# A change to a kernel

A Trainium2 kernel in Tile. Each change is traced through the code before it is run; then its result is given, and at the end why.

## The inputs

From the reference program:

~~~python
kernel_name = 'mk_gps_d2_gnn_r32_2c89e6'
~~~

The reference program's inputs, by name, type and shape:

~~~text
x: float32 [3125, 256]
src: int32 [53125]
dst: int32 [53125]
edge_type_64: int32 [53125]
edge_weight: float32 [53125]
L0_gnn_W: float32 [256, 256]
L0_gnn_b: float32 [256]
L0_mix_W_qkv: float32 [256, 768]
L0_mix_b_qkv: float32 [768]
L0_mix_W_out: float32 [256, 256]
L0_mix_b_out: float32 [256]
L0_ffn_router_w: float32 [32, 256]
L0_ffn_router_b: float32 [32]
L0_ffn_W1: float32 [32, 256, 64]
L0_ffn_b1: float32 [32, 64]
L0_ffn_W2: float32 [32, 64, 256]
L0_ffn_b2: float32 [32, 256]
L1_gnn_query_emb: float32 [256]
L1_gnn_Wq: float32 [256, 256]
L1_gnn_bq: float32 [256]
L1_gnn_Wk: float32 [256, 256]
L1_gnn_bk: float32 [256]
L1_gnn_Wv: float32 [256, 256]
L1_gnn_bv: float32 [256]
L1_gnn_rel_w: float32 [64, 64]
L1_gnn_Wo: float32 [256, 256]
L1_gnn_bo: float32 [256]
L1_gnn_gamma: float32 [256]
L1_gnn_beta: float32 [256]
L1_mix_W_qkv: float32 [256, 384]
L1_mix_W_out: float32 [128, 256]
L1_mix_b_out: float32 [256]
L1_ffn_W_gat: float32 [256, 16]
L1_ffn_att_src: float32 [4, 4]
L1_ffn_att_dst: float32 [4, 4]
L1_ffn_b_gat: float32 [16]
L1_ffn_ln_gamma: float32 [16]
L1_ffn_ln_beta: float32 [16]
L1_ffn_W1: float32 [4, 256, 512]
L1_ffn_b1: float32 [4, 512]
L1_ffn_W2: float32 [4, 512, 256]
L1_ffn_b2: float32 [4, 256]
L1_ffn_edge_index: int32 [2, 32768]
~~~

## The kernel

This version passes the check below. Parts that the changes do not touch are left out, as marked.

~~~python
import math
from contextlib import ExitStack
import numpy as np
import concourse.bacc as bacc
import concourse.bass as bass
import concourse.tile as tile
from concourse import mybir
from concourse.bass_utils import run_bass_kernel_spmd
from concourse.masks import make_identity
F32 = mybir.dt.float32
BF16 = mybir.dt.bfloat16
I32 = mybir.dt.int32
AF = mybir.ActivationFunctionType
OP = mybir.AluOpType
AX = mybir.AxisListType
PSUM = bass.MemoryType.PSUM
DRAM = bass.MemoryType.DRAM
P = 128
N = 3125
D = 256
KB = D // P
NT = 25
NP = NT * P
# ... lines 24 to 26 left out
C = 416
# ... lines 28 to 39 left out
SLOTS = [38, 25, 23, 22, 21, 20, 20, 19, 19, 18, 18, 17, 17, 17, 16, 16, 15, 15, 15, 14, 13, 13, 12, 11, 10]
SLOTS2 = [36, 23, 21, 20, 19, 18, 17, 17, 16, 15, 15, 14, 13, 13, 12, 10] + [0] * 9
GS = 40
# ... lines 43 to 47 left out
class Net:
    def __init__(self, ctx, tc, ins, out):
        self.tc, self.nc, self.a, self.out = tc, tc.nc, ins, out
        nc = self.nc
        self.const = const = ctx.enter_context(tc.tile_pool(name="const", bufs=1))
        self.dram = ctx.enter_context(tc.tile_pool(name="dram", bufs=1, space=DRAM))
        self.xs = const.tile([P, NT, D], F32, name="xs")
# ... lines 55 to 61 left out
        self.ident = const.tile([P, P], F32, name="ident")
# ... lines 63 to 65 left out
        self.iota = const.tile([P, P], F32, name="iota")
        nc.gpsimd.iota(self.iota, pattern=[[1, P]], base=0, channel_multiplier=0,
                       allow_small_or_imprecise_dtypes=True)
        self.iotap = const.tile([P, 1], F32, name="iotap")
        nc.gpsimd.iota(self.iotap, pattern=[[0, 1]], base=0, channel_multiplier=1,
                       allow_small_or_imprecise_dtypes=True)
        self.before = const.tile([P, P], F32, name="before")
        nc.vector.tensor_scalar(self.before, self.iota, self.iotap, None, op0=OP.is_lt)
# ... lines 74 to 89 left out
    def layernorm(self, work, src, dst, rstd=None):
# ... lines 91 to 123 left out
        self.dst = const.tile([P, C], I32, name="dst")
# ... lines 125 to 130 left out
        self.first = const.tile([P, C], F32, name="first")
# ... lines 132 to 144 left out
        nc.vector.tensor_scalar(first, cnt, 0.0, None, op0=OP.is_equal)
    def layer0(self):
# ... lines 147 to 149 left out
        agg = self.tables("agg", D)
        with ExitStack() as ctx:
# ... lines 152 to 173 left out
                    py = ps.tile([P, D], F32, name="py")
# ... lines 175 to 180 left out
                    pw = ps.tile([P, D], F32, name="py")
# ... lines 182 to 185 left out
                pw = ps.tile([P, D], F32, name="py")
                self.mm_rows(pw[0:1], b_v.unsqueeze(2), w_o, b_o)
                nc.scalar.copy(b_vo, pw[0:1])
            with tc.tile_pool(name="l0_ps2", bufs=1, space=PSUM) as ps, \
# ... lines 190 to 192 left out
                for t in range(NT):
# ... lines 194 to 209 left out
                    nc.scalar.activation(sd[:, 0, :], mv[:, :, 1], AF.Sqrt, bias=self.eps[:, 1:2],
                                         scale=float(D))
# ... lines 212 to 219 left out
                    nc.scalar.activation(k2, pkv[:, 0:D], AF.Square, bias=sd[:, 2, 1:2],
                                         scale=sd[:, 1, 1:2])
# ... lines 222 to 252 left out
                for t in range(NT):
                    po = ps.tile([P, D], F32, name="pq")
# ... lines 255 to 257 left out
            with tc.tile_pool(name="l0_edge", bufs=2) as ep, \
# ... lines 259 to 261 left out
                for b in range(C // CB):
# ... lines 263 to 269 left out
                    for i in range(CB):
# ... lines 271 to 278 left out
                        po = ps.tile([P, D], F32, name="pe")
# ... lines 280 to 282 left out
                        nc.gpsimd.indirect_dma_start(
                            out=agg[c % NTAB][:, :],
                            out_offset=bass.IndirectOffsetOnAxis(ap=self.sidx[:, c:c + 1], axis=0),
# ... lines 286 to 291 left out
    def experts(self):
        tc, nc, a = self.tc, self.nc, self.a
        NE, H = 32, 64
        M = NE * H // P
        with ExitStack() as ctx:
            big = ctx.enter_context(tc.tile_pool(name="ex_big", bufs=1, reuse_waits="tile"))
            work = ctx.enter_context(tc.tile_pool(name="ex_work", bufs=3, reuse_waits="tile"))
# ... lines 299 to 317 left out
            with tc.tile_pool(name="ex_ps1", bufs=2, space=PSUM, reuse_waits="tile") as ps:
# ... lines 319 to 341 left out
            with tc.tile_pool(name="ex_ps2", bufs=3, space=PSUM, reuse_waits="tile") as ps, \
                    tc.tile_pool(name="ex_h", bufs=1, reuse_waits="tile") as hp:
                for n0, w in COLS:
# ... lines 345 to 354 left out
                    for j in range(w // P):
                        t = n0 // P + j
                        po = ps.tile([P, D], F32, name="po")
# ... lines 358 to 377 left out
    def segment_max(self, pool, ps, vals, first, dr, dstf, hi, lo, top):
        nc = self.nc
        for g in range(0, CB, 4):
# ... lines 381 to 403 left out
            got = pool.tile([P, 4, NT, 4], F32, name="sm_got")
# ... lines 405 to 415 left out
    def look_up(self, pool, ps, table, width, hi, ohr, out, g, n=4):
# ... lines 417 to 424 left out
    def layer1(self):
        tc, nc, a = self.tc, self.nc, self.a
        HD, NR = 64, 64
        W = D + 4
        tabs = {n: self.dram.tile([NP, D], F32, name=f"{n}tab") for n in "qkv"}
        acc = self.tables("att", W)
        with ExitStack() as octx:
            keep = octx.enter_context(tc.tile_pool(name="l1_keep", bufs=1))
# ... lines 433 to 437 left out
            with ExitStack() as ctx:
# ... lines 439 to 483 left out
                with tc.tile_pool(name="l1_ps2", bufs=2, space=PSUM) as ps, \
# ... lines 485 to 515 left out
                    for t in range(NT):
                        po = ps.tile([P, D], F32, name="pk")
# ... lines 518 to 556 left out
            with tc.tile_pool(name="l1_edge2", bufs=2) as ep, \
                    tc.tile_pool(name="l1_ps4", bufs=3, space=PSUM) as ps:
                for b in range(C // CB):
# ... lines 560 to 564 left out
                    for g in range(0, CB, 4):
# ... lines 566 to 577 left out
                        for j in range(4):
# ... lines 579 to 586 left out
                            po = ps.tile([P, W], F32, name="po")
# ... lines 588 to 590 left out
                            nc.gpsimd.indirect_dma_start(
                                out=acc[c % NTAB][:, :],
                                out_offset=bass.IndirectOffsetOnAxis(ap=self.sidx[:, c:c + 1], axis=0),
                                in_=o, in_offset=None, compute_op=OP.add)
            with tc.tile_pool(name="l1_out", bufs=3) as work, \
                    tc.tile_pool(name="l1_ps5", bufs=2, space=PSUM) as ps:
                for t in range(NT):
# ... lines 598 to 614 left out
                    po = ps.tile([P, D], F32, name="po")
# ... lines 616 to 622 left out
    def routed(self):
        tc, nc, a = self.tc, self.nc, self.a
        NE, H, W = 4, 512, 20
        M = H // P
        htab = self.dram.tile([NP, W], F32, name="htab")
        with ExitStack() as octx:
            keep = octx.enter_context(tc.tile_pool(name="rt_keep", bufs=1))
            xT = keep.tile([P, KB, NP], F32, name="xT")
            gate = keep.tile([P, NT, NE], F32, name="gate")
# ... lines 632 to 639 left out
            with ExitStack() as ctx:
# ... lines 641 to 648 left out
                first = big.tile([P, C2], F32, name="first")
                w_g = self.load_kb(big, "w_g", a["gat_w"])
                att = big.tile([P, 5, 16], F32, name="att")
# ... lines 652 to 655 left out
                hx = big.tile([P, NT, W], F32, name="hx")
# ... lines 657 to 666 left out
                tmp = big.tile([P, NT, 16], F32, name="tmp")
# ... lines 668 to 696 left out
                own = big.tile([P, NT, W], F32, name="own")
# ... lines 698 to 705 left out
                agg = big.tile([P, NT, W], F32, name="agg")
# ... lines 707 to 749 left out
                nc.scalar.activation(s[:, :, 2], s[:, :, 1], AF.Sqrt, bias=self.eps[:, 0:1],
                                     scale=1.0 / 16)
# ... lines 752 to 755 left out
                sco = big.tile([P, NT, NE], F32, name="sco")
# ... lines 757 to 762 left out
                pick = big.tile([P, 2, NT, NE], F32, name="pick")
# ... lines 764 to 780 left out
            with tc.tile_pool(name="rt_h", bufs=2) as hp, \
                    tc.tile_pool(name="rt_ps4", bufs=3, space=PSUM) as ps:
                for n0, w in COLS:
                    for e in range(NE):
# ... lines 785 to 791 left out
                        for j in range(w // P):
                            t = n0 // P + j
                            po = ps.tile([P, D], F32, name="po")
# ... lines 795 to 806 left out
class Fast(Net):
# ... lines 808 to 829 left out
    def prepare(self, ctx):
        tc, nc, a = self.tc, self.nc, self.a
        keep = ctx.enter_context(tc.tile_pool(name="pr_keep", bufs=1, reuse_waits="tile"))
# ... lines 833 to 838 left out
        self.none = keep.tile([P, NT], I32, name="none")
# ... lines 840 to 848 left out
        with ExitStack() as ctx:
            one = ctx.enter_context(tc.tile_pool(name="pr_one", bufs=1, reuse_waits="tile"))
            work = ctx.enter_context(tc.tile_pool(name="pr_work", bufs=4, reuse_waits="tile"))
            ps = ctx.enter_context(tc.tile_pool(name="pr_ps", bufs=1, space=PSUM, reuse_waits="tile"))
# ... lines 853 to 862 left out
            G = 5
# ... lines 864 to 940 left out
    def ordered(self, one, ps, deg, parts, places=None):
        nc = self.nc
        NJ, G = parts.shape[1], 5
# ... lines 944 to 984 left out
        what = one.tile([P, G, NJ, NT], BF16, name="what")
        placed = ps.tile([P, NJ, NT], F32, name="g2a")
# ... lines 987 to 998 left out
    def sources(self, ctx):
        tc, nc, a = self.tc, self.nc, self.a
        B = 8
        keep = self.lists
# ... lines 1003 to 1005 left out
        self.place2 = keep.tile([P, 2, NT], F32, name="place2")
        self.flag2 = keep.tile([1, 1], I32, name="flag2")
        self.gl = self.dram.tile([NP * GS + E2, 1], I32, name="gl")
        one = ctx.enter_context(tc.tile_pool(name="g2_one", bufs=1, reuse_waits="tile"))
        work = ctx.enter_context(tc.tile_pool(name="g2_work", bufs=2, reuse_waits="tile"))
        ps = ctx.enter_context(tc.tile_pool(name="g2_ps", bufs=1, space=PSUM, reuse_waits="tile"))
        dst = one.tile([P, C2], I32, name="dst2")
# ... lines 1013 to 1015 left out
        nc.gpsimd.iota(other, pattern=[[P, C2]], base=NP * GS, channel_multiplier=1,
                       allow_small_or_imprecise_dtypes=True)
# ... lines 1018 to 1026 left out
        add = one.tile([P, NT, B + 1], F32, name="add2")
# ... lines 1028 to 1032 left out
        for b in range(C2 // B):
# ... lines 1034 to 1076 left out
            got = work.tile([P, B, NT], F32, name="got2", bufs=1)
# ... lines 1078 to 1091 left out
    def source_order(self):
        tc, nc = self.tc, self.nc
        with tc.tile_pool(name="g2_end", bufs=1, reuse_waits="tile") as one,                 tc.tile_pool(name="g2_end_ps", bufs=1, space=PSUM, reuse_waits="tile") as ps:
# ... lines 1095 to 1112 left out
    def source_lists(self, n, to=None):
# ... lines 1114 to 1116 left out
        after = mybir.DependencyInfo(mybir.DependencyClass.NoSync, mybir.DependencyReason.DATA)
        done = self.listed
# ... lines 1119 to 1132 left out
    def neighbours(self):
# ... lines 1134 to 1137 left out
        for t in range(NT):
            if SLOTS2[t]:
                nb = self.lists.tile([P, GS], I32, name=f"nb{t}")
# ... lines 1141 to 1148 left out
        self.windows[t] = ed = self.slotted.tile([P, 3 * SW], I32, name="ed", bufs=3)
# ... lines 1150 to 1152 left out
    def edges_of(self, t):
        nc = self.nc
        S = SLOTS[t]
        ed = self.windows.pop(t)
# ... lines 1157 to 1179 left out
    def relations(self, ctx):
        nc, a = self.nc, self.a
        HD, NR = 64, 64
        keep = ctx.enter_context(self.tc.tile_pool(name="rel_keep", bufs=1, side="right", reuse_waits="tile"))
# ... lines 1184 to 1195 left out
    def selectors(self, pool):
        nc = self.nc
        HD = 64
        S = max(SLOTS) + max(SLOTS) % 2
# ... lines 1200 to 1233 left out
    def summing(self, ep, eps, w_y):
        nc = self.nc
        for t in range(NT):
            S = SLOTS[t]
# ... lines 1238 to 1264 left out
    def first_mixer(self, ctx, q2T, nq, kvo):
        tc, nc, a = self.tc, self.nc, self.a
        big = ctx.enter_context(tc.tile_pool(name="mx_big", bufs=1, reuse_waits="tile"))
        work = ctx.enter_context(tc.tile_pool(name="mx_work", bufs=3, reuse_waits="tile"))
        ps = ctx.enter_context(tc.tile_pool(name="mx_ps", bufs=1, space=PSUM, reuse_waits="tile"))
# ... lines 1270 to 1323 left out
        def squares1(t):
# ... lines 1325 to 1332 left out
            nc.scalar.activation(r[:, 0, :], mv[:, :, 1], AF.Sqrt, bias=self.eps[:, 1:2],
                                 scale=float(D))
            made[t] = pqv, pkv, mv, r
        def squares2(t):
# ... lines 1337 to 1345 left out
            nc.scalar.activation(k2, pkv[:, 0:D], AF.Square, bias=r[:, 2, 1:2],
                                 scale=r[:, 1, 1:2])
# ... lines 1348 to 1396 left out
    def front(self, q2T, qT, kvtab, own):
        tc, nc, a = self.tc, self.nc, self.a
        NE, H = 32, 64
        M = NE * H // P
        with ExitStack() as ctx:
            big = ctx.enter_context(tc.tile_pool(name="l0_big", bufs=1, reuse_waits="tile"))
            ep = ctx.enter_context(tc.tile_pool(name="l0_edge", bufs=2, reuse_waits="tile"))
            eps = ctx.enter_context(tc.tile_pool(name="l0_eps", bufs=1, space=PSUM, reuse_waits="tile"))
# ... lines 1405 to 1416 left out
            fe = ctx.enter_context(tc.tile_pool(name="ff_ex", bufs=1, reuse_waits="tile"))
# ... lines 1418 to 1437 left out
            with ExitStack() as mctx:
                mixer = self.first_mixer(mctx, q2T, nq, kvo)
                step = next(mixer)
                mctx.enter_context(tc.manual_schedule(
                    engines={mybir.EngineType.Activation, mybir.EngineType.DVE, mybir.EngineType.PE}))
                at = 0
                while step is not None:
# ... lines 1445 to 1448 left out
                    step = next(mixer, None)
            fb = ctx.enter_context(tc.tile_pool(name="ff_big", bufs=1, reuse_waits="tile"))
            fw = ctx.enter_context(tc.tile_pool(name="ff_work", bufs=2, reuse_waits="tile"))
            ps = ctx.enter_context(tc.tile_pool(name="ff_ps", bufs=1, space=PSUM, reuse_waits="tile"))
            ctx.enter_context(tc.manual_schedule(
                engines={mybir.EngineType.Activation, mybir.EngineType.DVE, mybir.EngineType.PE}))
# ... lines 1455 to 1488 left out
            def chosen(ts, xT, out):
# ... lines 1490 to 1492 left out
                for j, t in enumerate(ts):
                    cols = slice(j * P, (j + 1) * P)
                    po = ps.tile([P, D], F32, name="ph", bufs=3)
# ... lines 1496 to 1510 left out
                nc.vector.tensor_tensor(oh, lg, mx.unsqueeze(2).to_broadcast([P, w, NE]), op=OP.is_equal)
                nc.vector.tensor_mul(oh, oh, upb)
                nc.vector.tensor_reduce(mx, oh, axis=AX.X, op=OP.min)
                nc.vector.tensor_tensor(oh, upb, mx.unsqueeze(2).to_broadcast([P, w, NE]), op=OP.is_equal)
                yield
# ... lines 1516 to 1518 left out
                for j in range(w):
                    nc.tensor.transpose(pt[:, j, :], oh[:, j, :], self.ident)
# ... lines 1521 to 1523 left out
                yield
            def experts(ts, xT, ohT, offT, more):
                w = len(ts)
                n = w * P
                pos = [ps.tile([P, 2, D], F32, name="po", bufs=2) for _ in range((w + 1) // 2)]
# ... lines 1529 to 1538 left out
                for m in range(M):
# ... lines 1540 to 1542 left out
                    more(0)
# ... lines 1544 to 1550 left out
                    more(1)
                for j, t in enumerate(ts):
                    nc.vector.scalar_tensor_tensor(self.xs[:, t, :], pos[j // 2][:, j % 2], 0.0,
                                                   self.xs[:, t, :], op0=OP.max, op1=OP.add)
# ... lines 1555 to 1557 left out
            def projections(ts):
# ... lines 1559 to 1561 left out
                for j, t in enumerate(ts):
                    xq = fw.tile([P, 2 * D], F32, name="xq")
                    self.layernorm(fw, self.xs[:, t, :], xq[:, D:])
                    cols = slice(j * P, (j + 1) * P)
                    yield
                    self.transpose_to(ps, xq[:, D:], xT[:, :, cols])
                    yield
# ... lines 1569 to 1573 left out
                    yield
                    pqm = ps.tile([P, D + P], F32, name="ph", bufs=3)
                    self.mm_rows(pqm, xT[:, :, cols], w_qm, biases[1])
                    nc.scalar.activation(xq[:, :D], pqm[:, 0:D], AF.Copy, scale=64 ** -0.5)
                    nc.vector.tensor_copy(vm[:, j, :], pqm[:, D:])
                    self.moved = nc.gpsimd.indirect_dma_start(
                        out=kvtab[:, :], in_=kv, in_offset=None,
                        out_offset=bass.IndirectOffsetOnAxis(ap=self.pid[:, t:t + 1], axis=0)).ins
                    nc.sync.dma_start(own[t * P:(t + 1) * P, :], xq)
                    yield
# ... lines 1584 to 1587 left out
                yield
# ... lines 1589 to 1593 left out
                nc.vector.tensor_reduce(m[:, 0:1], pk[:, :r], axis=AX.X, op=OP.max, negate=True)
# ... lines 1595 to 1600 left out
                yield
                pe = ps.tile([P, 4, P], F32, name="pT")
                ekT = fw.tile([P, 4, P], F32, name="h", bufs=4)
                for j in range(len(ts)):
                    nc.tensor.transpose(pe[:rows(ts[j]), j, :], ek[:, j * P:j * P + rows(ts[j])], self.ident)
# ... lines 1606 to 1609 left out
                yield
# ... lines 1611 to 1622 left out
                yield
            def run(steps, n=None):
                while steps and n != 0:
                    if next(steps, self) is self:
                        break
                    n = n and n - 1
            groups = [range(t0, min(t0 + 4, NT)) for t0 in range(0, NT, 4)]
# ... lines 1630 to 1633 left out
            while not ohs:
# ... lines 1635 to 1639 left out
            for i, ts in enumerate(groups):
# ... lines 1641 to 1648 left out
                def more(half):
                    halves[0] += 1
                    slots(1, upto)
                    self.source_lists(1 if tiles[0] < NT else 2, self.moved)
                    if half:
                        run(following, 1)
                        if halves[0] % 8 < 2:
                            run(after, 1)
                    else:
                        run(after, 1)
                    counts()
                experts(ts, xT, *ohs, more)
# ... lines 1661 to 1667 left out
    def layers(self):
        tc, nc, a = self.tc, self.nc, self.a
        HD, NR = 64, 64
        kvtab = self.dram.tile([NP, 2 * D], F32, name="kvtab")
        own = self.dram.tile([NP, 2 * D], F32, name="own")
        self.normed = self.dram.tile([NT, P, KB, P], F32, name="normed")
        with ExitStack() as octx:
            self.slotted = octx.enter_context(tc.tile_pool(name="slotted", bufs=1, reuse_waits="tile"))
            mix = octx.enter_context(tc.tile_pool(name="l1_mix", bufs=1, side="right", reuse_waits="tile"))
# ... lines 1677 to 1683 left out
            with ExitStack() as mctx:
                one = mctx.enter_context(tc.tile_pool(name="l1_q2", bufs=1, side="right", reuse_waits="tile"))
                q2T = one.tile([P, KB, NP], F32, name="q2T")
                self.front(q2T, qT, kvtab, own)
                self.source_order()
                self.source_lists(C2)
                with tc.tile_pool(name="l1_ctx", bufs=1, side="right", reuse_waits="tile") as cp, \
                        tc.tile_pool(name="l1_ps2", bufs=1, space=PSUM, reuse_waits="tile") as ps:
# ... lines 1692 to 1701 left out
                    nc.tensor.transpose(pc, ctx, self.ident)
# ... lines 1703 to 1707 left out
            keep = octx.enter_context(tc.tile_pool(name="l1_keep", bufs=1, reuse_waits="tile"))
# ... lines 1709 to 1712 left out
            with tc.tile_pool(name="l1_edge", bufs=2, reuse_waits="tile") as ep, \
                    tc.tile_pool(name="l1_ps3", bufs=1, space=PSUM, reuse_waits="tile") as ps:
                self.selectors(keep)
                def ready(t):
                    xq = ep.tile([P, 2 * D], F32, name="xq", bufs=3)
                    nc.sync.dma_start(xq, own[t * P:(t + 1) * P, :])
# ... lines 1719 to 1722 left out
                def scores(t, xq, q, typT, ohT):
                    S = SLOTS[t]
                    sc = ep.tile([P, S0, 4], F32, name="sc", bufs=3)
                    groups = []
                    for g in range(0, S, 4):
                        n = min(4, S - g)
                        if g % 8 == 0:
                            rr = self.relation_rows(ps, t, ohT, g)
                            if g + 8 < S:
# ... lines 1732 to 1734 left out
                        groups.append((g, n, kv))
                        for j in range(n):
                            nc.gpsimd.indirect_dma_start(
                                out=kv[:, j, :], out_offset=None, in_=kvtab[:, :],
# ... lines 1739 to 1742 left out
                        nc.vector.tensor_tensor(
                            k4, k4, rr[:, r0:r0 + n].unsqueeze(2).to_broadcast([P, n, 4, HD]), op=OP.add)
                        nc.vector.tensor_mul(k, k, q[:, None, :].to_broadcast([P, n, D]))
                        nc.vector.tensor_reduce(sc[:, g:g + n, :], k4, axis=AX.X, op=OP.add)
                    s4 = sc[:, :S].rearrange("p s h -> p h s")
                    nc.vector.tensor_tensor(s4, s4, self.voids[t][:, None, :].to_broadcast([P, 4, S]),
                                            op=OP.add)
                    m = ep.tile([P, 2, 4], F32, name="m")
                    nc.vector.tensor_reduce(m[:, 0, :], s4, axis=AX.X, op=OP.max)
                    nc.vector.tensor_tensor(sc[:, :S], sc[:, :S], m[:, 0:1, :].to_broadcast([P, S, 4]),
                                            op=OP.subtract)
                    nc.scalar.activation(sc[:, :S], sc[:, :S], AF.Exp)
                    nc.vector.tensor_reduce(m[:, 0, :], s4, axis=AX.X, op=OP.add)
                    nc.vector.reciprocal(m[:, 1, :], m[:, 0, :])
                    nc.vector.tensor_tensor(sc[:, :S], sc[:, :S], m[:, 1:2, :].to_broadcast([P, S, 4]),
                                            op=OP.mult)
                    return sc, groups
                def values(t, xq, sc, groups):
                    pu = ps.tile([P, D], F32, name="pu", bufs=2)
                    for i, (g, n, kv) in enumerate(groups):
                        if i % 3 == 1:
                            v4 = kv[:, :n, D:].rearrange("p j (h d) -> p j h d", d=HD)
                            nc.vector.tensor_mul(v4, v4, sc[:, g:g + n, :].unsqueeze(3).to_broadcast([P, n, 4, HD]))
                        for j in range(n):
                            s = g + j
                            v = kv[:, j, D:]
                            if i % 3 != 1:
                                for h in range(4):
                                    nc.scalar.activation(v[:, h * HD:(h + 1) * HD], v[:, h * HD:(h + 1) * HD],
                                                         AF.Copy, scale=sc[:, s, h:h + 1])
                            nc.tensor.matmul(pu, self.ident, v, start=(s == 0), stop=(s == SLOTS[t] - 1))
                    return pu
                def project(t, xq, pu, z, mv):
# ... lines 1776 to 1784 left out
                    nc.vector.tensor_add(self.xs[:, t, :], self.xs[:, t, :], pz[:, 1])
# ... lines 1786 to 1788 left out
                w_g = self.load_kb(keep, "w_g", a["gat_w"])
                att = keep.tile([P, 2, 16], F32, name="att")
                for j, n in enumerate(("gat_asrc", "gat_adst")):
                    nc.scalar.dma_start(att[:, j, :], row_bcast(a[n], P))
                self.htab = self.dram.tile([NP + 1, 20], F32, name="htab")
                none = keep.tile([1, 20], F32, name="none")
# ... lines 1795 to 1800 stand in the diff
                    mv = ep.tile([P, 5, 2], F32, name="rr_mv")
                    sd = ep.tile([P, 2, 5], F32, name="rr_sd")
                    for i, t in enumerate(ts):
                        nc.vector.bn_stats(st[:, i, :], self.xs[:, t, :])
                        nc.vector.bn_aggr(mv[:, i, :], st[:, i, :])
                    nc.scalar.activation(sd[:, 0, :n], mv[:, :n, 1], AF.Sqrt, bias=self.eps[:, 0:1])
                    nc.vector.reciprocal(sd[:, 1, :n], sd[:, 0, :n])
                    hx = ep.tile([P, 5, 20], F32, name="hx")
                    tmp = ep.tile([P, 5, 16], F32, name="rr_tmp")
                    for i, t in enumerate(ts):
                        xn = ep.tile([P, D], F32, name="xn")
                        nc.vector.tensor_scalar(xn, self.xs[:, t, :], mv[:, i, 0:1], sd[:, 1, i:i + 1],
                                                op0=OP.subtract, op1=OP.mult)
                        xT = ep.tile([P, KB, P], F32, name="uT")
                        self.transpose_to(ps, xn, xT)
                        ph = ps.tile([P, 16], F32, name="pz")
                        self.mm_rows(ph, xT, w_g)
                        nc.sync.dma_start(self.normed[t], xT)
                        nc.scalar.copy(hx[:, i, :16], ph)
# ... lines 1820 to 1825 stand in the diff
                            out_offset=bass.IndirectOffsetOnAxis(ap=self.pid[:, t:t + 1], axis=0)).ins
                        if t:
                            tc.declare_no_dep(ins, group="htab", reason="other nodes")
                        tc.add_to_no_dep_group("htab", ins)
                def norms(ts, z, mv):
                    n = len(ts)
# ... lines 1832 to 1834 left out
                    for i, t in enumerate(ts):
                        nc.vector.scalar_tensor_tensor(z[:, i, :], z[:, i, :], mv[:, i, 0:1], gam,
                                                       op0=OP.subtract, op1=OP.mult)
                        nc.vector.scalar_tensor_tensor(self.xs[:, t, :], z[:, i, :], sd[:, 1, i:i + 1],
                                                       self.xs[:, t, :], op0=OP.mult, op1=OP.add)
# ... lines 1840 to 1843 left out
                for t in range(NT + 1):
                    now = None
                    if t == 4:
                        self.neighbours()
                    if t < NT:
# ... lines 1849 to 1852 left out
                        now = t, xq, values(t, xq, sc, groups)
                    if last:
                        part = next(p for p in parts if last[0] in p)
# ... lines 1856 to 1863 left out
                    last = now
    def routed(self):
# ... lines 1866 to 1869 left out
        with cmp.Else():
            for t in range(NT):
                nc.gpsimd.indirect_dma_start(
                    out=self.xtab[:, :], in_=self.xs[:, t, :], in_offset=None,
                    out_offset=bass.IndirectOffsetOnAxis(ap=self.pid[:, t:t + 1], axis=0))
            for t0 in range(0, NT, 5):
                nc.sync.dma_start(self.xs[:, t0:t0 + 5, :],
                                  self.xtab[t0 * P:(t0 + 5) * P, :].rearrange("(t p) d -> p t d", p=P))
            Net.routed(self)
            Net.finish(self)
    def finish(self):
        pass
    def routed_by_slots(self):
        tc, nc, a = self.tc, self.nc, self.a
        NE, H = 4, 512
        M = H // P
        NF = 20
        free = [t for t in range(NT) if not SLOTS2[t]]
        busy = [t for t in range(NT) if SLOTS2[t]]
        with ExitStack() as ctx:
            keep = ctx.enter_context(tc.tile_pool(name="rt_keep", bufs=1, reuse_waits="tile"))
# ... lines 1891 to 1899 stand in the diff
            gate = keep.tile([P, NT, NE], F32, name="gate")
            w1 = keep.tile([P, NE, KB, H], F32, name="w1")
            w2 = keep.tile([P, NE, M, D], F32, name="w2")
            b1 = keep.tile([P, NE, M], F32, name="b1")
            nc.sync.dma_start(b1, a["rt_b1T"])
            b2 = keep.tile([3, NE * D], F32, name="b2_f")
            nc.sync.dma_start(b2, row_bcast(a["rt_b2"], 3))
            for e in range(NE):
                nc.sync.dma_start(w1[:, e], a["rt_w1"][e].rearrange("(k p) n -> p k n", p=P))
            for e in range(NE):
                nc.sync.dma_start(w2[:, e], a["rt_w2"][e].rearrange("(k p) n -> p k n", p=P))
            att = keep.tile([P, 5, 16], F32, name="att")
            for j, n in enumerate(("gat_asrc", "gat_adst", "gat_b", "gat_gamma", "gat_beta")):
                nc.sync.dma_start(att[:, j, :], row_bcast(a[n], P))
# ... lines 1914 to 1922 stand in the diff
                nc.vector.scalar_tensor_tensor(ap, ap, 0.2, ap, op0=OP.mult, op1=OP.max)
            def neighbours(t):
                S = SLOTS2[t]
                ed = work.tile([P, max(SLOTS2) + 1, 20], F32, name="ed", bufs=3)
                for s in range(S):
                    nc.gpsimd.indirect_dma_start(
                        out=ed[:, s, :], out_offset=None, in_=self.htab[:, :],
                        in_offset=bass.IndirectOffsetOnAxis(ap=self.nbrs[t][:, s:s + 1], axis=0))
                return ed
            def attend(t, ed, agg):
                S = SLOTS2[t]
                dst = hx[:, t:t + 1, 20:24]
                nc.vector.tensor_copy(ed[:, S, :], hx[:, t, :20])
                e = ed[:, :S + 1, 16:]
                nc.vector.tensor_add(e, e, dst.to_broadcast([P, S + 1, 4]))
                leaky(e)
# ... lines 1939 to 1956 stand in the diff
                f44 = f16.rearrange("p t (h e) -> p t h e", e=4)
                den = agg[:, :n, 16:]
                nc.vector.tensor_scalar(den, den, 1e-16, None, op0=OP.add)
# ... lines 1960 to 1984 stand in the diff
                    nc.vector.tensor_tensor(o, sco, s_b(4 + j, NE), op=OP.is_equal)
                    nc.vector.tensor_mul(o, o, upb)
                    nc.vector.tensor_reduce(s[:, :, 6], o, axis=AX.X, op=OP.min)
                    nc.vector.tensor_tensor(o, upb, s_b(6, NE), op=OP.is_equal)
# ... lines 1989 to 1994 stand in the diff
                nc.vector.tensor_mul(s[:, :, 5], s[:, :, 5], s[:, :, 4])
# ... lines 1996 to 2013 stand in the diff
                    steps.append((now, busy[i:i + 4], t))
            eds = {}
            aggs = {}
# ... lines 2017 to 2033 stand in the diff
                for m in range(M):
                    ph = ps.tile([P, 512], F32, name="ph", bufs=3)
                    for k in range(KB):
                        nc.tensor.matmul(ph[:, :w], w1[:, e, k, m * P:(m + 1) * P], xT[:, :len(ts), k, :],
                                         start=(k == 0), stop=(k == KB - 1))
                    nc.scalar.activation(h[:, m, :w], ph[:, :w], AF.Gelu, bias=b1[:, e, m:m + 1])
# ... lines 2040 to 2046 stand in the diff
                            nc.tensor.matmul(po[:, i], hs[i][:, m, j * P:(j + 1) * P], w2[:, e0 + i, m, :],
                                             start=False, stop=(i == 1 and m == M - 1))
# ... lines 2049 to 2066 stand in the diff
            def put(t):
                r = rows(t)
                ins = nc.gpsimd.indirect_dma_start(
                    out=self.out[:, :], in_=self.xs[:r, t, :], in_offset=None,
                    out_offset=bass.IndirectOffsetOnAxis(ap=self.pid[:r, t:t + 1], axis=0)).ins
                if puts:
                    tc.declare_no_dep(ins, group="out", reason="other nodes")
                tc.add_to_no_dep_group("out", ins)
                puts.append(t)
            def kept(t):
# ... lines 2077 to 2089 stand in the diff
                ts = range(t0, min(t0 + 4, NT))
                w = len(ts)
                xT = work.tile([P, 4, KB, P], F32, name="xT", bufs=2)
                nc.sync.dma_start(xT[:, :w], self.normed[t0:t0 + w].rearrange("t p k n -> p t k n"))
# ... lines 2094 to 2101 stand in the diff
                            outs(*last)
                            last = None
                    clock += 4.6 * w
                    last = ts, hs, e0
            outs(*last)
            while late:
                kept(late.pop(0))
def lay_out(i):
# ... lines 2110 to 2115 left out
    r["dst_row"], r["dstT"] = columns(f["dst"], NP - 1)
    d = r["dst_row"]
    r["dst_rows"], r["dst_first"] = d.reshape(NR, RE), d[::RE]
    r["dst_row1"] = np.append(d, d[-1:])
    win = []
    for v in (f["src"], f["edge_type_64"], f["edge_weight"].view(np.int32)):
        v = np.concatenate([v, np.zeros(C * P - E + SW, v.dtype)])
        win.append(np.lib.stride_tricks.sliding_window_view(v, SW)[:NW * SG:SG])
# ... lines 2124 to 2158 left out
def run(net):
    with net.tc.tile_pool(name="lists", bufs=1, reuse_waits="tile") as net.lists:
# ... lines 2161 to 2170 left out
def kernel(**inputs):
    nc = bacc.Bacc("TRN2", target_bir_lowering=False, num_devices=1, dynamic_dma_scratch_size=4096)
    arrays = {f"in_{k}": v for k, v in lay_out(inputs).items()}
    ins = {k[3:]: nc.dram_tensor(k, v.shape, mybir.dt.from_np(v.dtype), kind="ExternalInput").ap()
# ... lines 2175 to 2185 left out
~~~

## The check

Each version is built for the chip and then run in the instruction-level simulator with its race detector on. The run must end, and the outputs must be finite and agree with the reference within bounds. A version can fail by a data race, a semaphore race, a deadlock, NaN or inf, wrong values, a read of memory that it has not written, or a refusal by the build. The simulator fills memory that was never written with NaN and refuses most reads of bytes that still belong to an earlier tile. Tile gives a tile its slot at its first write; tiles of one tag take their slots in the order in which the code first writes them, while other ready work may be reordered; a deadlock over slots is found when the kernel is built.

## Change 1, to the kernel above

~~~diff
--- before.py
+++ after.py
@@ -1795,6 +1795,7 @@
                 nc.vector.memset(none, 0.0)
                 nc.vector.memset(none[:, 16:], -BIG)
                 nc.scalar.dma_start(self.htab[NP:NP + 1, :], none)
+                self.hown = self.dram.tile([P, NT, 20], F32, name="hown")
                 def router_rows(ts):
                     n, t0 = len(ts), ts[0]
                     st = ep.tile([P, 5, 6], F32, name="rr_st")
@@ -1820,6 +1821,7 @@
                     nc.vector.tensor_mul(tmp[:, :n], hx[:, :n, :16], att[:, 0:1, :].to_broadcast([P, n, 16]))
                     nc.vector.tensor_reduce(hx[:, :n, 16:], tmp[:, :n].rearrange("p t (h e) -> p t h e", e=4),
                                             axis=AX.X, op=OP.add)
+                    nc.sync.dma_start(self.hown[:, t0:t0 + n, :], hx[:, :n, :])
                     for i, t in enumerate(ts):
                         ins = nc.gpsimd.indirect_dma_start(
                             out=self.htab[:NP, :], in_=hx[:, i, :], in_offset=None,
@@ -1891,9 +1893,10 @@
             work = ctx.enter_context(tc.tile_pool(name="rt_work", bufs=3, reuse_waits="tile"))
             ps = ctx.enter_context(tc.tile_pool(name="rt_ps", bufs=1, space=PSUM, reuse_waits="tile"))
             ctx.enter_context(tc.manual_schedule(
-                engines={mybir.EngineType.Activation, mybir.EngineType.DVE}))
-            hx = keep.tile([P, NT, 24], F32, name="hx")
-            for t in free + busy:
+                engines={mybir.EngineType.Activation, mybir.EngineType.DVE, mybir.EngineType.PE}))
+            nb = len(busy)
+            hx = keep.tile([P, nb, 24], F32, name="hx")
+            for t in busy:
                 nc.gpsimd.indirect_dma_start(
                     out=hx[:, t, :20], out_offset=None, in_=self.htab[:, :],
                     in_offset=bass.IndirectOffsetOnAxis(ap=self.pid2[:, t:t + 1], axis=0))
@@ -1914,9 +1917,9 @@
             b2 = self.terms(keep, "b2", b2)
             up = keep.tile([P, NE], F32, name="up")
             nc.vector.tensor_scalar(up, self.iota[:, :NE], float(-NE), None, op0=OP.add)
-            his = keep.tile([P, NT, NT], F32, name="his")
-            nc.vector.tensor_tensor(his, self.iota[:, None, :NT].to_broadcast([P, NT, NT]),
-                                    self.place2[:, 0].unsqueeze(2).to_broadcast([P, NT, NT]), op=OP.is_equal)
+            his = keep.tile([P, nb, NT], F32, name="his")
+            nc.vector.tensor_tensor(his, self.iota[:, None, :NT].to_broadcast([P, nb, NT]),
+                                    self.place2[:, 0, :nb].unsqueeze(2).to_broadcast([P, nb, NT]), op=OP.is_equal)
             placed = ps.tile([P, NT, NE], F32, name="placed")
             f = keep.tile([P, NF, NE, D], F32, name="f")
             def leaky(ap):
@@ -1939,18 +1942,12 @@
                 m = work.tile([P, 1, 4], F32, name="m")
                 nc.vector.tensor_reduce(m[:, 0, :], e.rearrange("p s h -> p h s"), axis=AX.X, op=OP.max)
                 nc.vector.tensor_sub(e, e, m.to_broadcast([P, S + 1, 4]))
+                yield
                 nc.scalar.activation(e, e, AF.Exp)
                 h4 = ed[:, :S + 1, :16].rearrange("p s (h e) -> p s h e", e=4)
                 nc.vector.tensor_mul(h4, h4, e.unsqueeze(3).to_broadcast([P, S + 1, 4, 4]))
                 nc.vector.tensor_reduce(agg, ed[:, :S + 1, :].rearrange("p s w -> p w s"), axis=AX.X, op=OP.add)
-            def own(ts):
-                agg = work.tile([P, 5, 20], F32, name="agg")
-                nc.vector.tensor_copy(agg[:, :len(ts), :16], hx[:, ts[0]:ts[-1] + 1, :16])
-                nc.vector.memset(agg[:, :, 16:], 1.0)
-                return agg
-            def gates(ts, agg):
-                n = len(ts)
-                t0 = ts[0]
+            def gates(n, agg, pool, most, out):
                 def att_b(j):
                     return att[:, j:j + 1, :].to_broadcast([P, n, 16])
                 f16 = agg[:, :n, :16]
@@ -1960,25 +1957,26 @@
                 nc.vector.reciprocal(den, den)
                 nc.vector.tensor_mul(f44, f44, den.unsqueeze(3).to_broadcast([P, n, 4, 4]))
                 nc.vector.tensor_add(f16, f16, att_b(2))
-                s = work.tile([P, 5, 8], F32, name="s")[:, :n]
+                s = pool.tile([P, most, 8], F32, name="s")[:, :n]
                 def s_b(j, w):
                     return s[:, :, j:j + 1].to_broadcast([P, n, w])
                 nc.vector.tensor_reduce(s[:, :, 0], f16, axis=AX.X, op=OP.add)
                 nc.vector.tensor_scalar(s[:, :, 0], s[:, :, 0], 1.0 / 16, None, op0=OP.mult)
                 nc.vector.tensor_sub(f16, f16, s_b(0, 16))
-                tmp = work.tile([P, 5, 16], F32, name="tmp")[:, :n]
+                tmp = pool.tile([P, most, 16], F32, name="tmp")[:, :n]
                 nc.vector.tensor_mul(tmp, f16, f16)
                 nc.vector.tensor_reduce(s[:, :, 1], tmp, axis=AX.X, op=OP.add)
+                yield
                 nc.scalar.activation(s[:, :, 2], s[:, :, 1], AF.Sqrt, bias=self.eps[:, 0:1], scale=1.0 / 16)
                 nc.vector.reciprocal(s[:, :, 3], s[:, :, 2])
                 nc.vector.tensor_mul(f16, f16, s_b(3, 16))
                 nc.vector.tensor_mul(f16, f16, att_b(3))
                 nc.vector.tensor_add(f16, f16, att_b(4))
-                sco = work.tile([P, 5, NE], F32, name="sco")[:, :n]
+                sco = pool.tile([P, most, NE], F32, name="sco")[:, :n]
                 nc.vector.tensor_reduce(sco, f16.rearrange("p t (h e) -> p t e h", e=4), axis=AX.X, op=OP.add)
                 nc.vector.tensor_scalar(sco, sco, 0.25, None, op0=OP.mult)
                 upb = up[:, None, :].to_broadcast([P, n, NE])
-                pick = work.tile([P, 2, 5, NE], F32, name="pick")
+                pick = pool.tile([P, 2, most, NE], F32, name="pick")
                 for j in range(2):
                     nc.vector.tensor_reduce(s[:, :, 4 + j], sco, axis=AX.X, op=OP.max)
                     o = pick[:, j, :n]
@@ -1989,6 +1987,7 @@
                     if j == 0:
                         nc.vector.scalar_tensor_tensor(sco, o, -BIG, sco, op0=OP.mult, op1=OP.add)
                 nc.vector.tensor_sub(s[:, :, 5], s[:, :, 5], s[:, :, 4])
+                yield
                 nc.scalar.activation(s[:, :, 5], s[:, :, 5], AF.Exp)
                 nc.vector.tensor_scalar(s[:, :, 4], s[:, :, 5], 1.0, None, op0=OP.add)
                 nc.vector.reciprocal(s[:, :, 4], s[:, :, 4])
@@ -1996,18 +1995,21 @@
                 nc.vector.tensor_mul(pick[:, 0, :n], pick[:, 0, :n], s_b(4, NE))
                 nc.vector.tensor_mul(pick[:, 1, :n], pick[:, 1, :n], s_b(5, NE))
                 nc.vector.tensor_add(pick[:, 0, :n], pick[:, 0, :n], pick[:, 1, :n])
-                what = work.tile([P, 5, NT, NE], F32, name="what", bufs=1)
+                out.append(pick[:, 0, :n])
+            def to_places(ts, g):
+                n, t0 = len(ts), ts[0]
+                what = work.tile([P, 4, NT, NE], F32, name="what", bufs=1)
                 nc.vector.tensor_mul(what[:, :n], his[:, t0:t0 + n].unsqueeze(3).to_broadcast([P, n, NT, NE]),
-                                     pick[:, 0, :n].unsqueeze(2).to_broadcast([P, n, NT, NE]))
+                                     g.unsqueeze(2).to_broadcast([P, n, NT, NE]))
+                loss = []
+                for t in ts:
+                    loss.append(work.tile([P, P], F32, name="los", bufs=4))
+                    nc.vector.tensor_scalar(loss[-1], self.iota, self.place2[:, 1, t:t + 1], None, op0=OP.is_equal)
+                yield
                 for i, t in enumerate(ts):
-                    los = work.tile([P, P], F32, name="los", bufs=3)
-                    nc.vector.tensor_scalar(los, self.iota, self.place2[:, 1, t:t + 1], None, op0=OP.is_equal)
-                    nc.tensor.matmul(placed, los, what[:, i], start=(t == order[0]), stop=(t == order[-1]))
-            order = free + busy
+                    nc.tensor.matmul(placed, loss[i], what[:, i], start=(t == busy[0]), stop=(t == busy[-1]))
             steps = []
-            now = 1.25 * NT + 4
-            for i in range(0, len(free), 5):
-                steps.append((now, free[i:i + 5], None))
+            now = 1.25 * len(busy) + 4
             for i in range(0, len(busy), 4):
                 for t in busy[i:i + 4]:
                     now += 1.25 * SLOTS2[t]
@@ -2017,17 +2019,30 @@
             def more(ahead):
                 for t in busy[len(eds):len(eds) + ahead]:
                     eds[t] = neighbours(t)
-            def step():
-                _, ts, t = steps.pop(0)
-                if t is None:
-                    gates(ts, own(ts))
-                    return
+            def step(ts, t):
                 if ts[0] not in aggs:
-                    aggs[ts[0]] = work.tile([P, 5, 20], F32, name="agg")
-                attend(t, eds[t], aggs[ts[0]][:, t - ts[0], :])
+                    aggs[ts[0]] = work.tile([P, 4, 20], F32, name="agg")
+                agg = aggs[ts[0]]
+                yield from attend(t, eds[t], agg[:, t - ts[0], :])
                 more(1)
                 if t == ts[-1]:
-                    gates(ts, aggs[ts[0]])
+                    got = []
+                    yield from gates(len(ts), agg, work, 4, got)
+                    yield from to_places(ts, *got)
+            under = []
+            def go_on(clock=None):
+                while True:
+                    for u in list(under):
+                        if next(u, under) is under:
+                            under.remove(u)
+                    while steps and (clock is None or steps[0][0] + 8 < clock):
+                        _, ts, t = steps.pop(0)
+                        under.append(step(ts, t))
+                        next(under[-1])
+                        if clock is None:
+                            break
+                    if clock is not None or not (under or steps):
+                        return
             def hidden(ts, xT, e):
                 w = len(ts) * P
                 h = work.tile([P, M, 512], F32, name="h")
@@ -2040,7 +2055,7 @@
                 return h
             def outs(ts, hs, e0):
                 for j, t in enumerate(ts):
-                    po = ps.tile([P, 2, D], F32, name="po", bufs=3)
+                    po = ps.tile([P, 2, D], F32, name="po", bufs=4)
                     nc.tensor.matmul(po, self.ones3, b2[:, e0 * D:(e0 + 2) * D], start=True, stop=False)
                     for i in range(2):
                         for m in range(M):
@@ -2049,18 +2064,22 @@
                     if t < NF:
                         nc.scalar.copy(f[:, t, e0:e0 + 2, :], po)
                         continue
-                    if steps or len(done) == 0:
-                        while steps:
-                            step()
+                    if len(done) == 0:
+                        go_on()
+                        none = work.tile([P, NT], F32, name="none", bufs=1)
                         nc.vector.tensor_copy(gate, placed)
+                        nc.vector.tensor_reduce(none, gate, axis=AX.X, op=OP.add)
+                        nc.vector.tensor_scalar(none, none, 0.25, None, op0=OP.is_lt)
+                        nc.vector.tensor_mul(own[0], own[0], none.unsqueeze(2).to_broadcast([P, NT, NE]))
+                        nc.vector.tensor_add(gate, gate, own[0])
                         done.append(True)
                     for i in range(2):
                         add(t, e0 + i, po[:, i])
                     if e0 == NE - 2:
                         put(t)
-                    for _ in range(2):
+                    for i in range(2):
                         if late:
-                            kept(late.pop(0))
+                            (weighed if i and t % 5 < 4 else kept)(late.pop(0))
             def add(t, e, val):
                 nc.vector.scalar_tensor_tensor(self.xs[:, t, :], val, gate[:, t, e:e + 1], self.xs[:, t, :],
                                                op0=OP.mult, op1=OP.add)
@@ -2077,13 +2096,31 @@
                 for e in range(NE):
                     add(t, e, f[:, t, e, :])
                 put(t)
+            def weighed(t):
+                po = ps.tile([P, D], F32, name="po", bufs=4)
+                for e in range(NE):
+                    dg = work.tile([P, P], F32, name="los", bufs=4)
+                    nc.scalar.activation(dg, self.ident, AF.Copy, scale=gate[:, t, e:e + 1])
+                    nc.tensor.matmul(po, dg, f[:, t, e, :], start=(e == 0), stop=(e == NE - 1))
+                nc.vector.tensor_add(self.xs[:, t, :], self.xs[:, t, :], po)
+                put(t)
             done = []
             puts = []
             late = list(range(NF))
-            tmp = work.tile([P, NT, 16], F32, name="what", bufs=1)
-            nc.vector.tensor_mul(tmp, hx[:, :, :16], att[:, 1:2, :].to_broadcast([P, NT, 16]))
+            more(3)
+            own = []
+            with tc.tile_pool(name="rt_own", bufs=1, reuse_waits="tile") as once:
+                agg = once.tile([P, NT, 20], F32, name="agg")
+                nc.sync.dma_start(agg, self.hown[:, :, :])
+                nc.vector.memset(agg[:, :, 16:], 1.0)
+                for _ in gates(NT, agg, once, NT, own):
+                    pass
+                kept_own = keep.tile([P, NT, NE], F32, name="own")
+                nc.vector.tensor_copy(kept_own, own[0])
+                own[0] = kept_own
+            tmp = work.tile([P, nb, 16], F32, name="what", bufs=1)
+            nc.vector.tensor_mul(tmp, hx[:, :, :16], att[:, 1:2, :].to_broadcast([P, nb, 16]))
             nc.vector.tensor_reduce(hx[:, :, 20:], tmp.rearrange("p t (h e) -> p t h e", e=4), axis=AX.X, op=OP.add)
-            more(3)
             clock = 0.0
             last = None
             for t0 in range(0, NT, 4):
@@ -2094,8 +2131,7 @@
                 for e0 in (0, 2):
                     hs = []
                     for e in (e0, e0 + 1):
-                        while steps and steps[0][0] + 8 < clock:
-                            step()
+                        go_on(clock)
                         hs.append(hidden(ts, xT, e))
                         clock += 2.4 * w
                         if e == e0 and last:
~~~

### Trace

1. Hunks in order.
- `hown`: new DRAM tile [P, NT, 20].
- `router_rows`: new sync DMA of `hx[:, :n, :]` to `hown[:, t0:t0 + n, :]`.
- PE joins `manual_schedule`; `hx` shrinks to [P, nb, 24], gathered for `busy` only.
- `his` shrinks to [P, nb, NT].
- `attend` yields before `Exp`; `own()` is removed; `gates` takes `pool`, `most`, `out`.
- `s`, `tmp`, `sco`, `pick` come from `pool`; two yields are added.
- `to_places` is new: `what` (bufs=1), four `los` (bufs=4), a yield, then matmuls into `placed`.
- `step` becomes a generator; `go_on` interleaves steps; `agg` is [P, 4, 20], bufs 3.
- `po` bufs 3 to 4; the final gate is merged with `own[0]`; `weighed` is new.
- Pool `rt_own` computes own gates from `hown`; `more(3)` moves up.
- The main loop calls `go_on(clock)`.

2. Indices. `SLOTS2` has 16 nonzero entries first, so busy = 0..15 and nb = 16. `hx[:, t]`, `his[:, t0:t0 + n]` and `place2[:, 0, :nb]` stay in range. Groups are 0-3, 4-7, 8-11, 12-15, so n = 4 = `most`.

3. `hown`. The store follows the copies into `hx[:, i, :16]` and the reduce into `hx[:, :n, 16:]`, so all 20 columns are written. The load reads all 25 tiles; the callers of `router_rows` are left out. No `declare_no_dep` touches `hown`.

4. PSUM. `placed` is 25·4·4 = 400 B, 1 bank. `ph` is 2 KiB × 3 and `po` is 2·256·4 = 2 KiB × 4. That makes 8 banks; the Trainium skill, "PSUM — Partial Sum Buffer", gives 8 per partition. `weighed` shares tag `po` with a 1 KiB tile. Any use of `ps` inside `terms` is left out. `placed` holds its own bank, with start only at t = 0 and stop at t = 15, so other groups do not clear its bits.

5. Can one `go_on(clock)` start several steps? The inner `while` pops every step with `steps[0][0] + 8 < clock` and breaks only when `clock is None`. `now` starts at 1.25·16 + 4 = 24. Lines 2014 to 2016 add nothing visible to `now`, so the thresholds `now + 8` are:
- t0 77, t1 105.75, t2 132, t3 157, t4 180.75, t5 203.25, t6 224.5, t7 245.75
- t8 265.75, t9 284.5, t10 303.25, t11 320.75, t12 337, t13 353.25, t14 368.25, t15 380.75

6. The clock. `clock += 2.4 * w` stands in the `e` loop, 9.6 for w = 4. `clock += 4.6 * w` has the indentation of `last = ts, hs, e0`, so it runs once per `e0`, 18.4. One `e0` adds 37.6 and one group 75.2. `go_on` is called at base + 0, 9.6, 37.6, 47.2. The gap between calls alternates 9.6 and 28.0, and steps from t1 onward lie closer than 28 apart.

7. Calls by hand.
- Group 0: 0, 9.6, 37.6, 47.2. Nothing starts; `eds` = {0, 1, 2}.
- 75.2: nothing. 84.8: t0 starts.
- 112.8: t0 ends, `more(1)` gathers 3; t1 starts.
- 122.4: t1 ends, gathers 4.
- 150.4: t2 starts.
- 160.0: t2 ends, gathers 5; t3 starts.
- 188.0: t3 finishes `attend`, gathers 6, enters `gates`; t4 starts.
- 197.6: t3 advances; t4 ends, gathers 7; 203.25 is not reached.
- 225.6: t3 advances into `to_places`; t5 (203.25) and t6 (224.5) both start.

8. Is `eds[6]` present? It was gathered at 188.0, so the lookup succeeds. `eds` stays three ahead of the finished steps, and later double starts are checked in step 11.

9. The `ed` slots, `bufs=3`. `ed` of tile k + 3 needs the slot of tile k and is emitted after `attend(k)` has emitted its last read, the `tensor_reduce` into `agg`. At 225.6 the live tiles are ed5, ed6, ed7. `tensor_copy(ed[:, S, :], hx[:, t, :20])` on DVE for t5 and t6 touches tiles whose predecessors ed2 and ed3 finished earlier in DVE order. The gathers run on GpSimd and, for their slots, wait only on earlier-emitted work, so no cycle forms here.

10. Tag `m`, pool bufs 3: `m` is written by the max reduce and last read by `tensor_sub(e, e, m...)` before the yield, so it is not held across one.

11. Remaining calls.
- 235.2: t3 emits its matmuls; t5, t6 end, gather 8, 9.
- 263.2: t7 starts.
- 272.8: t7 gathers 10, enters `gates`; t8 starts.
- 300.8: t8 ends, gathers 11; t9 starts.
- 310.4: t7 enters `to_places`; t9 ends, gathers 12; t10 starts.
- 338.4: t7 matmuls; t10 ends, gathers 13; t11 and t12 start, both present in `eds`.
- 348.0: t11 gathers 14, enters `gates`; t12 ends, gathers 15.
- 376.0: t11 advances; t13, t14 start. Then `outs(*last)` handles tiles 16-19, all below NF.
- 385.6: t11 enters `to_places`; t13, t14 end; t15 starts.
- 413.6: t11 matmuls; t15 enters `gates`. After this `hidden`, `outs` reaches t = 20 and `go_on()` drains t15: Sqrt, Exp with `to_places`, matmuls.

12. `what` (bufs=1) and `los` (bufs=4). Each group writes them at one call and emits its four matmuls at the next: 225.6/235.2, 310.4/338.4, 385.6/413.6, then the drain. The last group's `what` write comes two rounds after group 2's matmuls were emitted. No write precedes the readers of the slot it needs. The `tmp` under tag `what` is read before the loop. Each t occurs once, so start and stop fall correctly.

13. `agg`, `s`, `tmp`, `sco`, `pick`, three slots each. At most two `gates` are open; agg12 takes agg0's slot, last read at 197.6. `agg[:, 3]` is filled last because `under` advances in start order: at 348.0 t11 follows t8-t10, and at 413.6 t15 follows t13, t14.

14. The drain holds `po`: the bias and expert matmuls for t = 20 are emitted first, then `go_on()`, the copy of `placed` and `add`. The `placed` matmuls need only DVE work emitted before that `add`. In `weighed`, `dg` takes `los` slots freed by earlier matmuls, and `po` slots are freed by earlier `nc.scalar.copy`s, `add`s or `tensor_add`s. ScalarE reads `ident` and a per-partition scale from SBUF, and `tensor_add` has one PSUM input.

15. Values. `dg` = diag(gate[:, t, e]), so `dg.T @ f` scales row p by its gate, summed over e, equal to `kept`. A placed row has gates summing to 1, an unplaced row to 0, so `is_lt 0.25` selects the own gate. `hown` is indexed by `xs` tile, as `gate` is. The old code treated sorted tiles 16-24 as having no neighbours, which matches the unplaced rows. Own `den` is 1.0 as before. How `place2` marks padding is left out.

16. `late`: `outs` runs for t = 20..23 twice and t = 24 twice, 10 visits with two pops each, 20 = NF. Each tile is put once.

17. SBUF. `hx` saves 864 B, `his` 900 B, `what` 400 B; `los` adds 512 B, `own` 400 B, `none` 100 B. `rt_own` adds 2000 + 800 + 1600 + 400 + 800 = 5600 B while `work` is open. The total cannot be formed from the printed lines.

18. Weighing. No slot cycle, bad index or unwritten read shows in the printed lines. The riskiest new access is the single `what` slot with four `los` slots held across a yield under a fixed PE order; `for i, t in enumerate(ts): nc.tensor.matmul(placed, loss[i], what[:, i], ...)` is emitted before the next group writes them. Space, with 8 of 8 banks and `rt_own`, is the next risk. The version is expected to pass.

Verdict before the run: it passes the check (chance of passing: 62 in 100).

### Result

The version passed the check.

## Why change 1 passed

A near version read memory that it had not written, or went out of bounds:

~~~text
RuntimeError: Attempt to read data for sbuf tensor hx_17102 (id: 2357) accessed memory that's potentially conflicting with
  - place_364 (line 956, 
~~~

From that version to this one (the hunks that bear on the fault; 3 others are left out):

~~~diff
--- before.py
+++ after.py
@@ -1895,9 +1895,9 @@
             ctx.enter_context(tc.manual_schedule(
                 engines={mybir.EngineType.Activation, mybir.EngineType.DVE, mybir.EngineType.PE}))
-            first = busy[0]
-            hx = keep.tile([P, NT - first, 24], F32, name="hx")
+            nb = len(busy)
+            hx = keep.tile([P, nb, 24], F32, name="hx")
             for t in busy:
                 nc.gpsimd.indirect_dma_start(
-                    out=hx[:, t - first, :20], out_offset=None, in_=self.htab[:, :],
+                    out=hx[:, t, :20], out_offset=None, in_=self.htab[:, :],
                     in_offset=bass.IndirectOffsetOnAxis(ap=self.pid2[:, t:t + 1], axis=0))
             gate = keep.tile([P, NT, NE], F32, name="gate")
@@ -2120,6 +2119,6 @@
                 nc.vector.tensor_copy(kept_own, own[0])
                 own[0] = kept_own
-            tmp = work.tile([P, NT - first, 16], F32, name="what", bufs=1)
-            nc.vector.tensor_mul(tmp, hx[:, :, :16], att[:, 1:2, :].to_broadcast([P, NT - first, 16]))
+            tmp = work.tile([P, nb, 16], F32, name="what", bufs=1)
+            nc.vector.tensor_mul(tmp, hx[:, :, :16], att[:, 1:2, :].to_broadcast([P, nb, 16]))
             nc.vector.tensor_reduce(hx[:, :, 20:], tmp.rearrange("p t (h e) -> p t h e", e=4), axis=AX.X, op=OP.add)
             clock = 0.0
~~~

The place most open to a fault was the size of `hx`. The gather `for t in busy:` writes `hx[:, t, :20]` for the tiles with a nonzero `SLOTS2` entry only, yet `nc.vector.tensor_mul(tmp, hx[:, :, :16], ...)` reads every row of the tile. The rule is the checker's, as the message applies it: it refuses most reads of bytes that still belong to an earlier tile, so here each byte that this `tensor_mul` reads must have been written under that tile's name. The line `hx = keep.tile([P, nb, 24], F32, name="hx")` with `nb = len(busy)` keeps it: `SLOTS2` has 16 nonzero entries first, so busy is 0 to 15, and all 16 rows are gathered.

The near version took `first = busy[0]`, which is 0, so `NT - first` gave 25 rows, of which 9 were never gathered. The message names a read of `hx_17102` that conflicts with `place_364`. The part of it shown names no instruction; the reader is likely that `tensor_mul` over `hx[:, :, :16]`, since `attend` reads busy rows only.

Before the change the same read covered 25 rows and was safe because the gather ran over `free + busy`. The pass is a simulator result; no chip run is shown.

The trace in hindsight. The forecast was right. Step 2 decided it: busy is 0 to 15 and nb is 16. It closed the point as a range check and did not set the whole-tile read `hx[:, :, :16]` against the gathered rows; step 18 ranked the `what` and `los` slots above it. Steps 3, 4, 15 and 17 rested partly on lines not printed. The result settles the open doubts on PSUM banks, the SBUF space for `rt_own`, the slot order under `manual_schedule` and the padding in `place2`, for this build and these inputs.

To carry over. When a change fills a tile for a subset of indices, evaluate the tile's row count from the constants and compare it with the rows written, then find every full-slice read such as `hx[:, :, :16]`.
